# A change to a kernel

A Trainium2 kernel in raw Bass. Each change is traced through the code before it is run; then its result is given, and at the end why.

## The inputs

From the reference program:

~~~python
kernel_name = 'mk_vit_tower_d1_tok_img768_r4_ecd18a'
~~~

The reference program's inputs, by name, type and shape:

~~~text
x: float32 [2, 32, 128, 128]
L0_tok_conv_w: float32 [128, 32, 8, 8]
L0_tok_conv_b: float32 [128]
L0_tok_ln1_g: float32 [2, 128]
L0_tok_ln1_b: float32 [2, 128]
L0_tok_qkv_w: float32 [2, 128, 1536]
L0_tok_out_w: float32 [2, 512, 128]
L0_tok_out_b: float32 [2, 128]
L0_tok_ln2_g: float32 [2, 128]
L0_tok_ln2_b: float32 [2, 128]
L0_tok_ff1_w: float32 [2, 128, 512]
L0_tok_ff1_b: float32 [2, 512]
L0_tok_ff2_w: float32 [2, 512, 128]
L0_tok_ff2_b: float32 [2, 128]
L0_tok_lnf_g: float32 [128]
L0_tok_lnf_b: float32 [128]
L0_tok_head_w: float32 [128, 192]
L0_tok_head_b: float32 [192]
L0_attn_W_qkv: float32 [192, 576]
L0_attn_W_out: float32 [192, 192]
L0_attn_b_out: float32 [192]
L0_ffn_w_fc: float32 [768, 192]
L0_ffn_b_fc: float32 [768]
L0_ffn_w_proj: float32 [192, 768]
L0_ffn_b_proj: float32 [192]
L0_ffn_alpha_e: float32 [3]
L0_ffn_alpha_r: float32 [3]
~~~

## The kernel

This version passes the check below. Parts that the changes do not touch are left out, as marked.

~~~python
from contextlib import ExitStack
import numpy as np
import concourse.bass as bass
from concourse import mybir
F32 = mybir.dt.float32
F32R = mybir.dt.float32r
ALU = mybir.AluOpType
ACT = mybir.ActivationFunctionType
AX_X = mybir.AxisListType.X
P = 128
IMAGES, LAYERS = 2, 2
CHANNELS, SIDE, PATCH = 32, 128, 8
TOKENS = (SIDE // PATCH) ** 2
TILES = TOKENS // P
D = 128
KCONV = CHANNELS * PATCH * PATCH // P
HEADS, DH = 8, 64
INNER = HEADS * DH
PAIRS = INNER // P
FF = 512
FC = FF // P
# ... lines 22 to 27 stand in the diff
EMBED, RATIO = (96, 144, 192), (2, 3, 4)
MIX = len(EMBED) * len(RATIO)
SEG = 48
HSEG, ESEG = HMAX // SEG, E // SEG
EPS_LN, EPS_Z = 1e-5, 1e-6
STEPS = IMAGES * LAYERS
COL = {}
for _name, _n in (("conv_b", 1), ("ln1_g", LAYERS), ("ln1_b", LAYERS), ("ln2_g", LAYERS), ("ln2_b", LAYERS),
                  ("ff1_b", LAYERS * FC), ("lnf_g", 1), ("lnf_b", 1), ("b_fc", HC)):
    COL[_name] = (sum(n for _, n in COL.values()), _n)
NCOL = sum(n for _, n in COL.values())
# ... lines 39 to 43 left out
CONV_AT = (0, 1, 4, 8, 12, KCONV)
CONV_PIECES = len(CONV_AT) - 1
def build(nc, small, embed0, patches1, qkv_w, rest_w, rows, mix, fc_w, proj_w, head_w, aqkv_w, aout_w, out):
    with ExitStack() as ctx:
        def sb(name, shape, dt=F32):
            return ctx.enter_context(nc.sbuf_tensor(name, shape, dt))
        def sem(name):
            return ctx.enter_context(nc.semaphore(name))
        def sems(name):
            return [sem(f"{name}{i}") for i in range(IMAGES)]
        def per_image(name, shape):
# ... lines 55 to 83 stand in the diff
        headw = sb("headw", [P, E])
        aoutw = sb("aoutw", [EC, ECH, E])
# ... lines 86 to 94 stand in the diff
        fcb = sb("fcb", [P, HC])
        projb = sb("projb", [P, E])
# ... lines 97 to 100 left out
        def ff2w(l, c):
            at = PAIRS * D + FF + c * D
# ... lines 103 to 109 left out
        mv = per_image("mv", [P, TILES, 2])
        var = per_image("var", [P, TILES])
        rstd = per_image("rstd", [P, TILES])
# ... lines 113 to 119 stand in the diff
        rksum = per_image("rksum", [P, PAIRS])
        ktok = shared("ktok", [P, TILES, INNER])
        vtok = shared("vtok", [P, TILES, INNER])
# ... lines 123 to 126 left out
        qn = shared("qn", [P, TILES, INNER])
        qT = shared("qT", [P, TILES, INNER])
        ctxbd = shared("ctxbd", [P, PAIRS, P])
        cw = shared("cw", [P, PAIRS, D])
        hid = shared("hid", [P, FC, TOKENS])
# ... lines 132 to 146 stand in the diff
        SB_, CB = bank[6], bank[7]
        FF2, FF2_LAST = KB, VB
        HB = [KB[0], SB_]
        T3, T4 = [KB[1], KB[0]], [SB_, CB]
        FB = [[SB_, CB, KB[0]], [KB[0], KB[1], SB_]]
        loaded = {n: sem(f"loaded_{n}") for n in (
# ... lines 153 to 155 left out
        consts_set = sem("consts_set")
        alpha_ready = sem("alpha_ready")
        mix_psum = sem("mix_psum")
# ... lines 159 to 165 left out
        stats_done, mv_done, var_ready, rstd_ready, xn_ready, turned, yT_ready, yT_hi_ready, yT_lo_ready = (
            sems(n) for n in ("stats_done", "mv_done", "var_ready", "rstd_ready", "xn_ready", "turned", "yT_ready",
                              "yT_hi_ready", "yT_lo_ready"))
# ... lines 169 to 171 left out
        yT3_hi0_ready = sem("yT3_hi0_ready")
# ... lines 173 to 180 left out
        h_ready, hb_ready, h2_ready, outs_ready = (
            sems(n) for n in ("h_ready", "hb_ready", "h2_ready", "outs_ready"))
# ... lines 183 to 195 stand in the diff
            return 2 * l + 1
        LNF, LN3, LN4 = 2 * LAYERS, 2 * LAYERS + 1, 2 * LAYERS + 2
        block = ctx.enter_context(nc.Block())
        @block.sync
        def _(sp):
            half = KCONV // 2
            for j in range(CONV_PIECES):
                at = slice(CONV_AT[j], CONV_AT[j + 1])
# ... lines 204 to 229 left out
        def _(pe):
# ... lines 231 to 241 left out
            def weight_left(dst, left, right, low_ready, chunks=1, stages=("high", "low")):
                return split_product([(0, 0), (1, 0), (0, 1)], dst, left, right, low_ready, chunks, stages)
            def weight_right(dst, left, right, low_ready, chunks=1, stages=("high", "low")):
                return split_product([(0, 0), (0, 1), (1, 0)], dst, left, right, low_ready, chunks, stages)
# ... lines 246 to 261 left out
            def turn_norm(i, n, dst):
                pe.wait_ge(xn_ready[i], n + 1)
                for t in range(TILES):
# ... lines 265 to 272 stand in the diff
                pe.wait_ge(yT_hi_ready[i], LN1(l) + 1)
                for b in range(2):
                    for c in range(2):
                        at = INNER + (2 * b + c) * P
# ... lines 277 to 355 left out
                mm.then_inc(ff2_done[i], 1)
            def mix_fc_masks():
# ... lines 358 to 366 stand in the diff
                    mm = nc.tensor.matmul(KB[1][:, at:at + ESEG + 1], mask_h[:, c * P:(c + 1) * P], alpha_eseg[:],
                                          start=True, stop=True)
                mm.then_inc(mix_psum, 1)
            def head(i):
                pe.wait_ge(loaded["head"], 16)
                pe.wait_ge(yT_ready[i], LNF + 1)
                for t in range(TILES):
# ... lines 374 to 389 stand in the diff
                    pe.wait_ge(x_new[1], LAYERS)
                if i == 0:
                    pe.wait_ge(x_mid[1], LAYERS)
# ... lines 393 to 454 stand in the diff
                if i and first == 0:
                    pe.wait_ge(outs_ready[0], TILES)
                for c in range(first, last):
                    pe.wait_ge(hid3_ready, HC * i + c + 1)
# ... lines 459 to 503 left out
            turn_norm(1, LN2(1), QB[0])
            ff1(1, 1)
            turn_norm(0, LN3, T3)
# ... lines 507 to 531 stand in the diff
            for g in range(3):
                fc3(1, g)
            proj3(1, 0, HC)
        @block.vector
        def _(dve):
            def norm_stats(i, n, src, width, ready, count):
                dve.wait_ge(ready, count)
                for t in range(TILES):
                    nc.vector.bn_stats(stats[i][:, t, :], src[:, t, 0:width]).then_inc(stats_done[i], 1)
                for t in range(TILES):
                    dve.wait_ge(stats_done[i], TILES * n + t + 1)
                    nc.vector.bn_aggr(mv[i][:, t, :], stats[i][:, t, :]).then_inc(mv_done[i], 1)
                dve.wait_ge(mv_done[i], TILES * (n + 1))
                nc.vector.tensor_scalar(var[i][:], mv[i][:, :, 1], EPS_LN, None, ALU.add).then_inc(var_ready[i], 1)
            def norm_apply(i, n, src, width):
                dve.wait_ge(rstd_ready[i], n + 1)
                for t in range(TILES):
                    last = nc.vector.tensor_scalar(xn[i][:, t, 0:width], src[:, t, 0:width], mv[i][:, t, 0:1],
                                                   rstd[i][:, t:t + 1], ALU.subtract, ALU.mult)
                last.then_inc(xn_ready[i], 1)
            def norm_out_hi(i, n, bankof, g, b):
                dve.wait_ge(turned[i], n + 1)
                nc.vector.tensor_scalar(yT_hi[i][:], bankof[:, 0:TOKENS], g, b, ALU.mult,
                                        ALU.add).then_inc(yT_hi_ready[i], 1)
            def norm_out_lo(i, n):
                dve.wait_ge(yT_ready[i], n + 1)
                dve.wait_ge(yT_hi_ready[i], n + 1)
                nc.vector.tensor_tensor(yT_lo[i][:], yT[i][:], yT_hi[i][:].bitcast(F32),
# ... lines 560 to 572 stand in the diff
            def x_from_embedding(i, bankof):
                dve.wait_ge(emb_turned[i], 1)
# ... lines 575 to 621 left out
            def add_ff(l, i, banks):
                dve.wait_ge(ff2_done[i], l + 1)
                dve.wait_ge(xb_ready[i], 2 * l + 2)
                for t in range(TILES):
                    last = nc.vector.tensor_tensor(x[i][:, t, :], banks[t][:, 0:D], xb[i][:, t, :], ALU.add)
                last.then_inc(x_new[i], 1)
            def bias_row(name):
                return rows_sb[:, ROW[name]:ROW[name] + E].unsqueeze(1).to_broadcast([P, TILES, E])
            def h_from_head(i):
                dve.wait_ge(head_done, i + 1)
                dve.wait_ge(loaded["rows"], 16)
# ... lines 633 to 675 stand in the diff
                nc.vector.tensor_tensor(h[i][:].rearrange("p t e -> p (t e)"), VB[1][:, 0:TILES * E],
                                        hb[i][:].rearrange("p t e -> p (t e)"), ALU.add).then_inc(h2_ready[i], 1)
            def add_ff3(i):
                dve.wait_ge(hb_ready[i], 2)
                for t in range(TILES):
                    dve.wait_ge(proj_done, TILES * i + t + 1)
                    nc.vector.tensor_tensor(outs[i][:, t, :], QB[t][:, 0:E], hb[i][:, t, :],
                                            ALU.add).then_inc(outs_ready[i], 1)
# ... lines 684 to 689 stand in the diff
            nc.vector.tensor_scalar(alpha_mask_e[:], mask_e, alpha_e, alpha_r, ALU.mult, ALU.mult).then_inc(alpha_ready, 1)
            nc.vector.tensor_scalar(alpha_eseg[:, 0:ESEG], mask_eseg, alpha_e, alpha_r, ALU.mult, ALU.mult)
            nc.vector.tensor_scalar(alpha_eseg[:, ESEG:], ones[0:MIX, 0:1], alpha_e, alpha_r,
                                    ALU.mult, ALU.mult).then_inc(alpha_ready, 1)
            x_from_embedding(0, KB[1])
            norm_stats(0, LN1(0), x[0], D, x_ready[0], 1)
            def qkv0_low_part(n):
                at = slice((1, 0, 2)[n] * INNER, ((1, 0, 2)[n] + 1) * INNER)
# ... lines 698 to 745 left out
            norm_apply(0, LN3, h[0], E)
            norm_out3(0, LN3, T3)
            add_ff(1, 1, FF2_LAST)
# ... lines 749 to 780 stand in the diff
            norm_out3(1, LN4, T4)
            add_ff3(0)
            add_ff3(1)
        @block.scalar
        def _(act):
            def embedding_bias(i, bankof):
                act.wait_ge(conv_done, i + 1)
                nc.scalar.activation(embT[i][:], bankof[:, 0:TOKENS], ACT.Identity,
# ... lines 789 to 795 stand in the diff
                act.wait_ge(mix_psum, 2)
                nc.scalar.activation(proj_mix[:].rearrange("p c s -> p (c s)"), KB[1][:, 0:HC * (ESEG + 1)],
                                     ACT.Copy).then_inc(mix_copied, 1)
            def norm_out(i, n, bankof, g, b):
                act.wait_ge(turned[i], n + 1)
                if n != LNF:
                    act.wait_ge(yT_hi_ready[i], n + 1)
                nc.scalar.activation(yT[i][:], bankof[:, 0:TOKENS], ACT.Identity, bias=b,
# ... lines 804 to 815 stand in the diff
                for c in range(PAIRS):
# ... lines 817 to 820 left out
            def q_exp(l, i, t):
                act.wait_ge(qsub_ready[i], TILES * l + t + 1)
                nc.scalar.activation(q[i][:, t, :], q[i][:, t, :], ACT.Exp).then_inc(qexp_ready[i], 1)
# ... lines 824 to 835 left out
            def q_to_sbuf(l, i, t):
                act.wait_ge(q_turned[i], TILES * l + t + 1)
                nc.scalar.activation(qT[i][:, t, :], QB[t][:], ACT.Copy).then_inc(qT_odd_ready[i], 1)
            def gelu(l, i):
                for c in range(FC):
                    act.wait_ge(ff1_done[i], 2 * l + c // 2 + 1)
                    src = (SB_ if c < 2 else CB)
# ... lines 843 to 858 stand in the diff
                    act.wait_ge(fc_done, HC // 2 * i + hc // 2 + 1)
                    src = FB[i][hc // 2]
                    nc.scalar.activation(hid3[i][:, hc, :], src[:, (hc % 2) * TOKENS:(hc % 2 + 1) * TOKENS],
                                         ACT.Gelu_apprx_tanh, bias=fcb[:, hc:hc + 1]).then_inc(hid3_ready, 1)
            copy_fc_masks()
            act.wait_ge(loaded["small"], 16)
# ... lines 865 to 872 left out
            for s in range(STEPS):
# ... lines 874 to 902 left out
                if s == 0:
                    act.wait_ge(loaded["qkv1"], 16)
                    for third in (1, 0, 2):
                        at = slice(third * INNER, (third + 1) * INNER)
                        weight_high_part("qkv1", qkvw[1][:, at], qkvw_parts[1][0][:, at])
            copy_proj_masks()
            norm_out(1, LN2(1), QB[0], col("ln2_g", 1), col("ln2_b", 1))
            gelu(1, 1)
# ... lines 911 to 927 stand in the diff
        def _(pool):
# ... lines 929 to 931 left out
            def norm_out_lo(i, n):
                pool.wait_ge(yT_ready[i], n + 1)
                pool.wait_ge(yT_hi_ready[i], n + 1)
# ... lines 935 to 942 left out
            def normalise_q(l, i, t):
                pool.wait_ge(rqsum_ready[i], TILES * l + t + 1)
                nc.gpsimd.tensor_tensor(qn[i][:, t, :].rearrange("p (h d) -> p h d", h=HEADS),
                                        q[i][:, t, :].rearrange("p (h d) -> p h d", h=HEADS),
                                        rqsum[i][:, t, :].unsqueeze(2).to_broadcast([P, HEADS, DH]),
                                        ALU.mult).then_inc(qn_ready[i], 1)
            def add_bias3(i, which, row, ready):
                pool.wait_ge(ready, 1)
                nc.gpsimd.tensor_tensor(hb[i][:], h[i][:], row.unsqueeze(1).to_broadcast([P, TILES, E]),
                                        ALU.add).then_inc(hb_ready[i], 1)
# ... lines 953 to 966 stand in the diff
                for c in range(HC):
                    view = projw[:, c, :].rearrange("p (s n) -> p s n", n=SEG)
                    last = nc.gpsimd.tensor_tensor(view, view,
                                                   proj_mix[:, c, 0:ESEG].unsqueeze(2).to_broadcast([P, ESEG, SEG]),
                                                   ALU.mult)
                last.then_inc(mixed_weights, 1)
            def weight_low_part(name, n, raw, hi, lo):
                pool.wait_ge(split_hi[name], n)
                nc.gpsimd.tensor_tensor(lo, raw, hi.bitcast(F32), ALU.subtract).then_inc(split_lo[name], 1)
# ... lines 976 to 983 left out
            for s in range(STEPS):
# ... lines 985 to 1002 left out
                    add_bias(i, "out_b", l, x_new[i], l)
# ... lines 1004 to 1010 stand in the diff
                if s == 1:
# ... lines 1012 to 1016 left out
                if s == 0:
                    weight_low_part("ff1_0", 1, ff1w_all(0), ff1w_parts[0][0][:], ff1w_parts[0][1][:])
# ... lines 1019 to 1025 stand in the diff
            mix_proj()
            rsqrt(1, LN3)
            rsqrt(0, LN4)
            add_bias3(0, "b_proj", projb[:], h2_ready[0])
            add_bias3(1, "b_out", rows_sb[:, ROW["b_out"]:ROW["b_out"] + E], h_ready[1])
            rsqrt(1, LN4)
# ... lines 1032 to 1037 stand in the diff
    a = {k: np.asarray(v) for k, v in inputs.items()}
    T = "L0_tok_"
# ... lines 1040 to 1044 left out
    patches1 = _chunks(xt[1], P)
    cols = [a[T + "conv_b"][None]]
# ... lines 1047 to 1054 stand in the diff
    rest = [np.concatenate([_chunks(a[T + "out_w"][l], P).reshape(P, -1), a[T + "ff1_w"][l],
                            _chunks(a[T + "ff2_w"][l], P).reshape(P, -1)], axis=1) for l in range(LAYERS)]
    mask_h = np.array([[u < r * e for u in range(HMAX)] for e in EMBED for r in RATIO], np.float32)
    mask_e = np.array([[u < e for u in range(E)] for e in EMBED for r in RATIO], np.float32)
    alpha_e = np.repeat(a["L0_ffn_alpha_e"], len(RATIO))[:, None]
    alpha_r = np.tile(a["L0_ffn_alpha_r"], len(EMBED))[:, None]
# ... lines 1061 to 1069 stand in the diff
    nc = bacc.Bacc("TRN2", target_bir_lowering=False, num_devices=1)
    args = {k: nc.dram_tensor(f"in_{k}", v.shape, F32, kind="ExternalInput").ap() for k, v in host.items()}
# ... lines 1072 to 1076 left out
~~~

## The check

Each version is built for the chip and then run in the instruction-level simulator with its race detector on. The run must end, and the outputs must be finite and agree with the reference within bounds. A version can fail by a data race, a semaphore race, a deadlock, NaN or inf, wrong values, a read of memory that it has not written, or a refusal by the build. The simulator fills memory that was never written with NaN and refuses most reads of bytes that still belong to an earlier tile.

## Change 1, to the kernel above

~~~diff
--- before.py
+++ after.py
@@ -22,6 +22,9 @@
 E = 192
 EC = 96
 ECH = E // EC
+EA, EB = 128, 64
+HG = 6
+KVW = EC + HG
 H3, D3 = 12, 16
 HMAX = 768
 HC = HMAX // P
@@ -55,29 +58,29 @@
             return [sb(f"{name}{i}", shape) for i in range(IMAGES)]
         def shared(name, shape):
             return [sb(name, shape)] * IMAGES
-        small_sb = sb("small_sb", [P, P + EC + NCOL])
+        small_sb = sb("small_sb", [P, P + KVW + NCOL])
         ident = small_sb[:, 0:P]
-        headmask = small_sb[0:EC, P:P + EC]
+        headmask = small_sb[0:EC, P:P + KVW]
         def col(name, n=0, parts=P):
-            at = P + EC + COL[name][0] + n
+            at = P + KVW + COL[name][0] + n
             return small_sb[0:parts, at:at + 1]
         embed_sb = sb("embed_sb", [P, KCONV, D + TOKENS])
         patches1_sb = sb("patches1_sb", [P, KCONV, TOKENS])
         spare = embed_sb[:].rearrange("p c n -> p (c n)")
         qkvw = [sb("qkvw0", [P, 3 * INNER]), spare[:, 0:3 * INNER]]
-        aqkvw = spare[0:EC, 3 * INNER:3 * INNER + ECH * 3 * E].rearrange("p (c n) -> p c n", c=ECH)
+        aqkvw = spare[:, 3 * INNER:3 * INNER + ECH * 3 * E].rearrange("p (c n) -> p c n", c=ECH)
         fc_at = 3 * INNER + ECH * 3 * E
-        fcw_raw = spare[0:EC, fc_at:fc_at + ECH * HMAX].rearrange("p (c n) -> p c n", c=ECH)
+        fcw_raw = spare[:, fc_at:fc_at + ECH * HMAX].rearrange("p (c n) -> p c n", c=ECH)
         def parts(name, shape):
             return sb(f"{name}_hi", shape, F32R), sb(f"{name}_lo", shape, F32R)
         qkvw_parts = [parts(f"qkvw{l}", [P, 3 * INNER]) for l in range(LAYERS)]
         ff1w_parts = [parts(f"ff1w{l}", [P, FF]) for l in range(LAYERS)]
-        aqkvw_parts = parts("aqkvw", [EC, ECH, 3 * E])
-        fcw_parts = parts("fcw", [EC, ECH, HMAX])
+        aqkvw_parts = parts("aqkvw", [P, ECH, 3 * E])
+        fcw_parts = parts("fcw", [P, ECH, HMAX])
         restw = [sb(f"restw{l}", [P, PAIRS * D + FF + FC * D]) for l in range(LAYERS)]
         rows_sb = sb("rows_sb", [P, NROW])
-        mix_sb = sb("mix_sb", [MIX, HMAX + E + HSEG + ESEG + 2])
-        mix_at = np.cumsum([0, HMAX, E, HSEG, ESEG, 1, 1])
+        mix_sb = sb("mix_sb", [MIX, HMAX + E + EB + HSEG + ESEG + 2])
+        mix_at = np.cumsum([0, HMAX, E + EB, HSEG, ESEG, 1, 1])
         mask_h, mask_e, mask_hseg, mask_eseg, alpha_e, alpha_r = (
             mix_sb[:, int(a):int(b)] for a, b in zip(mix_at[:-1], mix_at[1:]))
         projw_raw = sb("projw_raw", [P, HC, E])
@@ -86,9 +89,9 @@
         ones = sb("ones", [P, E])
         minus_half = sb("minus_half", [P, TILES])
         alpha = sb("alpha", [MIX, P])
-        alpha_mask_e = sb("alpha_mask_e", [MIX, E])
+        alpha_mask_e = sb("alpha_mask_e", [MIX, E + EB])
         alpha_eseg = sb("alpha_eseg", [MIX, ESEG + 1])
-        fc_mix = sb("fc_mix", [EC, ECH, HSEG])
+        fc_mix = sb("fc_mix", [P, ECH, HSEG])
         proj_mix = sb("proj_mix", [P, HC, ESEG + 1])
         fcw = fcw_raw
         projw = projw_raw
@@ -113,7 +116,8 @@
         xn = per_image("xn", [P, TILES, E])
         yT = per_image("yT", [P, TOKENS])
         yT_hi, yT_lo = (list(z) for z in zip(*(parts(f"yT{i}", [P, TOKENS]) for i in range(IMAGES))))
-        yT3_hi, yT3_lo = (list(z) for z in zip(*(parts(f"yT3_{i}", [EC, ECH, TOKENS]) for i in range(IMAGES))))
+        yT3_hi, yT3_lo = (list(z) for z in zip(*(parts(f"yT3_{i}", [P, TOKENS]) for i in range(IMAGES))))
+        yT3_rest = [sb(f"yT3_rest{i}", [P, TOKENS], F32R) for i in range(IMAGES)]
         nkmax = per_image("nkmax", [P, PAIRS])
         kexp = shared("kexp", [P, PAIRS, TOKENS])
         ksum = per_image("ksum", [P, PAIRS])
@@ -132,15 +136,14 @@
         qk3m = [b[:, :, 0:2 * E] for b in q]
         qk3e = [b[:].rearrange("p c t -> p (c t)").rearrange("p (t n) -> p t n", t=TILES)[:, :, 0:2 * E] for b in kexp]
         qk3 = [b[:, :, 0:2 * E] for b in ktok]
-        v3 = [b[:, :, 0:E] for b in vtok]
-        qks3 = [b[:, :, 0:E] for b in qT]
-        qz3 = [b[:, :, 0:E] for b in qn]
+        v3 = per_image("v3", [P, TILES, ECH, KVW])
+        att3 = [b[:, :, 0:E] for b in qn]
         hid3 = [patches1_sb[:, HC * i:HC * (i + 1), :] for i in range(IMAGES)]
-        kv3 = per_image("kv3", [EC, ECH, EC])
+        kv3 = per_image("kv3", [EC, ECH, KVW])
         den3 = per_image("den3", [P, TILES, H3])
         z3 = per_image("z3", [P, TILES, H3])
-        qzT3 = per_image("qzT3", [EC, ECH, TOKENS])
-        cw3 = per_image("cw3", [EC, ECH, E])
+        qT3 = per_image("qT3", [EC, ECH, TOKENS])
+        attT3 = per_image("attT3", [EC, ECH, TOKENS])
         outs = per_image("outs", [P, TILES, E])
         bank = [ctx.enter_context(nc.psum_tensor(f"bank{i}", [P, 512], F32)) for i in range(8)]
         KB, QB, VB = bank[0:2], bank[2:4], bank[4:6]
@@ -183,13 +186,12 @@
         stored = sem("stored")
         head_done, qk3_done, v3_done, qk3m_ready, qk3e_ready, qk3_ready, v3_ready = (
             sem(n) for n in ("head_done", "qk3_done", "v3_done", "qk3m_ready", "qk3e_ready", "qk3_ready", "v3_ready"))
-        kv3_done, kv3_ready, qks3_ready, den3_sum, den3_ready, z3_ready, qz3_ready = (
-            sem(n) for n in ("kv3_done", "kv3_ready", "qks3_ready", "den3_sum", "den3_ready",
-                             "z3_ready", "qz3_ready"))
-        ksum3_done = sem("ksum3_done")
-        cw3_done, cw3_ready, qz3_turned, qzT3_ready, out3_done, fc_done, hid3_ready, proj_done = (
-            sem(n) for n in ("cw3_done", "cw3_ready", "qz3_turned", "qzT3_ready", "out3_done", "fc_done",
-                             "hid3_ready", "proj_done"))
+        kv3_done, kv3_ready, q3_turned, qT3_ready, num3_done, den3_ready, z3_ready, att3_ready = (
+            sem(n) for n in ("kv3_done", "kv3_ready", "q3_turned", "qT3_ready", "num3_done", "den3_ready",
+                             "z3_ready", "att3_ready"))
+        att3_turned, attT3_ready, out3_done, fc_done, hid3_ready, proj_done = (
+            sem(n) for n in ("att3_turned", "attT3_ready", "out3_done", "fc_done", "hid3_ready", "proj_done"))
+        lo_rest_cleared = sem("lo_rest_cleared")
         def LN1(l):
             return 2 * l
         def LN2(l):
@@ -265,8 +267,8 @@
                     if n <= LNF:
                         mm = nc.tensor.transpose(dst[:, t * P:(t + 1) * P], xn[i][:, t, 0:D], ident)
                     else:
-                        for c in range(ECH):
-                            mm = nc.tensor.transpose(dst[c][0:EC, t * P:(t + 1) * P], xn[i][:, t, c * EC:(c + 1) * EC], ident)
+                        mm = nc.tensor.transpose(dst[0][:, t * P:(t + 1) * P], xn[i][:, t, 0:EA], ident)
+                        mm = nc.tensor.transpose(dst[1][0:EB, t * P:(t + 1) * P], xn[i][:, t, EA:E], ident)
                 mm.then_inc(turned[i], 1)
             def qkv_k(l, i):
                 pe.wait_ge(split_lo[f"qkv{l}"], 1)
@@ -358,9 +360,9 @@
                 pe.wait_ge(loaded["mix"], 16)
                 pe.wait_ge(alpha_ready, 3)
                 for c in range(ECH):
-                    nc.tensor.matmul(SB_[0:EC, c * HSEG:(c + 1) * HSEG], alpha_mask_e[:, c * EC:(c + 1) * EC],
+                    nc.tensor.matmul(SB_[:, c * HSEG:(c + 1) * HSEG], alpha_mask_e[:, c * P:(c + 1) * P],
                                      mask_hseg, start=True, stop=True)
-                nc.tensor.matmul(SB_[:, 128:128 + E], alpha[:], mask_e, start=True, stop=True).then_inc(mix_psum, 1)
+                nc.tensor.matmul(SB_[:, 128:128 + E], alpha[:], mask_e[:, 0:E], start=True, stop=True).then_inc(mix_psum, 1)
             def mix_proj_masks():
                 for c in range(HC):
                     at = c * (ESEG + 1)
@@ -374,16 +376,26 @@
                     mm = nc.tensor.matmul(HB[i][:, t * E:(t + 1) * E], yT[i][:, t * P:(t + 1) * P], headw[:],
                                           start=True, stop=True)
                 mm.then_inc(head_done, 1)
+            def rows192_right(dst, i, t, n, at, stages, low_ready):
+                left_hi = yT3_hi[i][:, t * P:(t + 1) * P]
+                left_lo = yT3_lo[i][:, t * P:(t + 1) * P]
+                left_rest = yT3_rest[i][:, t * P:(t + 1) * P]
+                if "high" in stages:
+                    nc.tensor.matmul(dst, left_hi, aqkvw_parts[0][:, 0, at], start=True, stop=False)
+                    nc.tensor.matmul(dst, left_hi, aqkvw_parts[1][:, 0, at], start=False, stop=False)
+                if "low" in stages:
+                    pe.wait_ge(*low_ready)
+                    nc.tensor.matmul(dst, left_lo, aqkvw_parts[0][:, 0, at], start=False, stop=False)
+                    nc.tensor.matmul(dst, left_rest, aqkvw_parts[0][:, 1, at], start=False, stop=False)
+                    return nc.tensor.matmul(dst, left_rest, aqkvw_parts[1][:, 1, at], start=False, stop=True)
             def qkv3(i):
                 pe.wait_ge(split_lo["aqkv"], ECH)
-                pe.wait_ge(yT_hi_ready[i], LN3)
+                pe.wait_ge(lo_rest_cleared, 2)
                 pe.wait_ge(yT3_hi0_ready, i + 1)
                 for stage in ("high", "low"):
                     for t in range(TILES):
-                        mm = weight_right(QB[t][:, 0:2 * E],
-                                          lambda part, c: (yT3_hi, yT3_lo)[part][i][:, c, t * P:(t + 1) * P],
-                                          lambda part, c: aqkvw_parts[part][:, c, 0:2 * E],
-                                          (yT_lo_ready[i], LN3), ECH, stages=(stage,))
+                        mm = rows192_right(QB[t][:, 0:2 * E], i, t, LN3, slice(0, 2 * E), (stage,),
+                                           (yT_lo_ready[i], LN3))
                         if stage == "low":
                             mm.then_inc(qk3_done, 1)
                 if i == 0:
@@ -393,62 +405,66 @@
                 else:
                     pe.wait_ge(h2_ready[0], 1)
                 for t in range(TILES):
-                    weight_right(VB[t][:, 0:E],
-                                 lambda part, c: (yT3_hi, yT3_lo)[part][i][:, c, t * P:(t + 1) * P],
-                                 lambda part, c: aqkvw_parts[part][:, c, 2 * E:3 * E],
-                                 (yT_lo_ready[i], LN3), ECH).then_inc(v3_done, 1)
-            def k3_over_tokens(i):
+                    rows192_right(VB[t][:, 0:E], i, t, LN3, slice(2 * E, 3 * E), ("high", "low"),
+                                  (yT_lo_ready[i], LN3)).then_inc(v3_done, 1)
+            def context3(i):
                 pe.wait_ge(qk3_ready, TILES * i + TILES)
-                for t in range(TILES):
-                    nc.tensor.matmul(KB[1][:, 0:E], ones[:, 0:P], qk3[i][:, t, E:2 * E],
-                                     start=(t == 0), stop=False)
-                nc.tensor.matmul(KB[1][:, 0:E], ones[0:1, 0:P], ones[0:1, 0:E],
-                                 start=False, stop=True).then_inc(ksum3_done, 1)
-            def context3(i):
                 pe.wait_ge(v3_ready, TILES * i + TILES)
+                pe.wait_ge(consts_set, 5)
                 for c in range(ECH):
                     for t in range(TILES):
-                        mm = nc.tensor.matmul(KB[0][0:EC, c * EC:(c + 1) * EC], v3[i][:, t, c * EC:(c + 1) * EC],
-                                              qk3[i][:, t, E + c * EC:E + (c + 1) * EC],
+                        mm = nc.tensor.matmul(KB[0][0:EC, c * KVW:(c + 1) * KVW],
+                                              qk3[i][:, t, E + c * EC:E + (c + 1) * EC], v3[i][:, t, c, :],
                                               start=(t == 0), stop=(t == TILES - 1))
                 mm.then_inc(kv3_done, 1)
-            def context_out3(i):
-                pe.wait_ge(loaded["aout"], 16)
-                pe.wait_ge(kv3_ready, i + 1)
-                for c in range(ECH):
-                    mm = nc.tensor.matmul(VB[0][0:EC, c * E:(c + 1) * E], kv3[i][:, c, :], aoutw[:, c, :],
-                                          start=True, stop=True)
-                mm.then_inc(cw3_done, 1)
             def turn_q3(i):
-                pe.wait_ge(qz3_ready, i + 1)
+                pe.wait_ge(qk3_ready, TILES * i + TILES)
                 for t in range(TILES):
                     for c in range(ECH):
                         at = c * TOKENS + t * P
-                        mm = nc.tensor.transpose(QB[0][0:EC, at:at + P], qz3[i][:, t, c * EC:(c + 1) * EC], ident)
-                mm.then_inc(qz3_turned, 1)
+                        mm = nc.tensor.transpose(QB[0][0:EC, at:at + P], qk3[i][:, t, c * EC:(c + 1) * EC], ident)
+                mm.then_inc(q3_turned, 1)
+            def numerators3(i):
+                pe.wait_ge(kv3_ready, 2 * (i + 1))
+                pe.wait_ge(qT3_ready, i + 1)
+                for t in range(TILES):
+                    for c in range(ECH):
+                        at = (t * ECH + c) * KVW
+                        mm = nc.tensor.matmul(KB[1][:, at:at + KVW], qT3[i][:, c, t * P:(t + 1) * P], kv3[i][:, c, :],
+                                              start=True, stop=True)
+                mm.then_inc(num3_done, 1)
+            def turn_att3(i):
+                pe.wait_ge(att3_ready, i + 1)
+                for t in range(TILES):
+                    for c in range(ECH):
+                        at = c * TOKENS + t * P
+                        mm = nc.tensor.transpose(VB[0][0:EC, at:at + P], att3[i][:, t, c * EC:(c + 1) * EC], ident)
+                mm.then_inc(att3_turned, 1)
             def attend3(i, t):
                 if t == 0:
-                    pe.wait_ge(cw3_ready, i + 1)
-                    pe.wait_ge(qzT3_ready, i + 1)
+                    pe.wait_ge(loaded["aout"], 16)
+                    pe.wait_ge(attT3_ready, i + 1)
                 for c in range(ECH):
-                    mm = nc.tensor.matmul(VB[1][:, t * E:(t + 1) * E], qzT3[i][:, c, t * P:(t + 1) * P],
-                                          cw3[i][:, c, :], start=(c == 0), stop=(c == ECH - 1))
+                    mm = nc.tensor.matmul(VB[1][:, t * E:(t + 1) * E], attT3[i][:, c, t * P:(t + 1) * P],
+                                          aoutw[:, c, :], start=(c == 0), stop=(c == ECH - 1))
                 if t == TILES - 1:
                     mm.then_inc(out3_done, 1)
             def fc3(i, g):
                 if g == 0:
                     pe.wait_ge(split_lo["fc"], ECH)
-                    pe.wait_ge(yT_hi_ready[i], LN4)
                     pe.wait_ge(yT3_hi0_ready, IMAGES + i + 1)
-                if g == 0 and i == 0:
-                    pe.wait_ge(yT_lo_ready[i], LN4)
                 dst = FB[i][g]
                 for j in range(2):
                     hc = 2 * g + j
-                    mm = weight_left(dst[:, j * TOKENS:(j + 1) * TOKENS],
-                                     lambda part, c: fcw_parts[part][:, c, hc * P:(hc + 1) * P],
-                                     lambda part, c: (yT3_hi, yT3_lo)[part][i][:, c, :],
-                                     (yT_lo_ready[i], LN4), ECH)
+                    at = slice(hc * P, (hc + 1) * P)
+                    out_ = dst[:, j * TOKENS:(j + 1) * TOKENS]
+                    nc.tensor.matmul(out_, fcw_parts[0][:, 0, at], yT3_hi[i][:], start=True, stop=False)
+                    nc.tensor.matmul(out_, fcw_parts[1][:, 0, at], yT3_hi[i][:], start=False, stop=False)
+                    if g == 0 and j == 0:
+                        pe.wait_ge(yT_lo_ready[i], LN4)
+                    nc.tensor.matmul(out_, fcw_parts[0][:, 0, at], yT3_lo[i][:], start=False, stop=False)
+                    nc.tensor.matmul(out_, fcw_parts[0][:, 1, at], yT3_rest[i][:], start=False, stop=False)
+                    mm = nc.tensor.matmul(out_, fcw_parts[1][:, 1, at], yT3_rest[i][:], start=False, stop=True)
                 mm.then_inc(fc_done, 1)
             def proj3(i, first, last):
                 pe.wait_ge(mixed_weights, 2)
@@ -507,25 +523,25 @@
             ff2(1, 1, FF2_LAST)
             qkv3(0)
             turn_norm(1, LNF, CB)
-            k3_over_tokens(0)
+            turn_q3(0)
+            context3(0)
             head(1)
-            context3(0)
-            turn_q3(0)
-            context_out3(0)
-            attend3(0, 0)
+            numerators3(0)
             turn_norm(1, LN3, T3)
-            attend3(0, 1)
+            turn_att3(0)
+            for t in range(TILES):
+                attend3(0, t)
             qkv3(1)
             turn_norm(0, LN4, T4)
-            k3_over_tokens(1)
+            turn_q3(1)
             context3(1)
             fc3(0, 0)
-            context_out3(1)
-            turn_q3(1)
+            numerators3(1)
             fc3(0, 1)
+            turn_att3(1)
+            fc3(0, 2)
             for t in range(TILES):
                 attend3(1, t)
-            fc3(0, 2)
             proj3(0, 0, 4)
             turn_norm(1, LN4, T4)
             proj3(0, 4, HC)
@@ -560,13 +576,13 @@
                                         ALU.subtract).then_inc(yT_lo_ready[i], 1)
             def norm_out3(i, n, banks):
                 dve.wait_ge(turned[i], n + 1)
-                nc.vector.tensor_copy(yT3_hi[i][:, 0, :], banks[0][0:EC, 0:TOKENS]).then_inc(yT3_hi0_ready, 1)
+                nc.vector.tensor_copy(yT3_hi[i][:], banks[0][:, 0:TOKENS]).then_inc(yT3_hi0_ready, 1)
                 dve.wait_ge(yT3_hi0_ready, IMAGES * (n - LN3) + i + 1)
-                nc.vector.tensor_tensor(yT3_lo[i][:, 0, :], banks[0][0:EC, 0:TOKENS], yT3_hi[i][:, 0, :].bitcast(F32),
+                nc.vector.tensor_tensor(yT3_lo[i][:], banks[0][:, 0:TOKENS], yT3_hi[i][:].bitcast(F32),
                                         ALU.subtract)
                 dve.wait_ge(yT_hi_ready[i], n)
-                nc.vector.tensor_tensor(yT3_lo[i][:, 1, :], banks[1][0:EC, 0:TOKENS], yT3_hi[i][:, 1, :].bitcast(F32),
-                                        ALU.subtract).then_inc(yT_lo_ready[i], 1)
+                nc.vector.tensor_tensor(yT3_rest[i][EB:P, :], banks[1][0:EB, 0:TOKENS],
+                                        yT3_rest[i][0:EB, :].bitcast(F32), ALU.subtract).then_inc(yT_lo_ready[i], 1)
             def weight_low_part(name, n, raw, hi, lo):
                 dve.wait_ge(split_hi[name], n)
                 nc.vector.tensor_tensor(lo, raw, hi.bitcast(F32), ALU.subtract).then_inc(split_lo[name], 1)
@@ -633,43 +649,43 @@
                 nc.vector.tensor_tensor(h[i][:], HB[i][:, 0:TILES * E].rearrange("p (t e) -> p t e", t=TILES),
                                         bias_row("head_b"), ALU.add).then_inc(h_ready[i], 1)
             def phi3_min(i, t):
-                dve.wait_ge(qk3_done, TILES * i + t + 1)
-                nc.vector.tensor_scalar(qk3m[i][:, t, :], QB[t][:, 0:2 * E], 0.0, None,
+                dve.wait_ge(qk3e_ready, TILES * i + t + 1)
+                nc.vector.tensor_scalar(qk3m[i][:, t, :], qk3e[i][:, t, :], 1.0, None,
                                         ALU.min).then_inc(qk3m_ready, 1)
-            def phi3_sum(i, t):
-                dve.wait_ge(qk3e_ready, TILES * i + t + 1)
-                nc.vector.scalar_tensor_tensor(out=qk3[i][:, t, :], in0=QB[t][:, 0:2 * E], scalar=0.0,
-                                               in1=qk3e[i][:, t, :], op0=ALU.max, op1=ALU.add).then_inc(qk3_ready, 1)
-            def q3_times_k_sum(i):
-                dve.wait_ge(ksum3_done, i + 1)
-                nc.vector.tensor_tensor(qks3[i], qk3[i][:, :, 0:E],
-                                        KB[1][:, 0:E].unsqueeze(1).to_broadcast([P, TILES, E]),
-                                        ALU.mult).then_inc(qks3_ready, 1)
-            def k3_denominator(i):
-                dve.wait_ge(qks3_ready, i + 1)
-                nc.vector.tensor_reduce(den3[i][:],
-                                        qks3[i].rearrange("p t (h d) -> p t h d", d=D3),
-                                        AX_X, ALU.add).then_inc(den3_sum, 1)
+            def phi3_max(i, t):
+                dve.wait_ge(qk3m_ready, TILES * i + t + 1)
+                nc.vector.scalar_tensor_tensor(out=qk3[i][:, t, :], in0=QB[t][:, 0:2 * E], scalar=1.0,
+                                               in1=qk3m[i][:, t, :], op0=ALU.add, op1=ALU.max).then_inc(qk3_ready, 1)
+            def kv3_masked(i):
+                dve.wait_ge(kv3_done, i + 1)
+                kv = KB[0][0:EC, 0:ECH * KVW].rearrange("p (c e) -> p c e", c=ECH)
+                nc.vector.tensor_tensor(kv3[i][:, :, 0:EC], kv[:, :, 0:EC],
+                                        headmask[:, 0:EC].unsqueeze(1).to_broadcast([EC, ECH, EC]),
+                                        ALU.mult).then_inc(kv3_ready, 1)
+                nc.vector.scalar_tensor_tensor(out=kv3[i][:, :, EC:KVW], in0=kv[:, :, EC:KVW], scalar=1.0,
+                                               in1=headmask[:, EC:KVW].unsqueeze(1).to_broadcast([EC, ECH, HG]),
+                                               op0=ALU.add, op1=ALU.mult).then_inc(kv3_ready, 1)
+            def num3(i):
+                return KB[1][:, 0:TILES * ECH * KVW].rearrange("p (n e) -> p n e", e=KVW)
             def z3_from_denominator(i):
-                dve.wait_ge(den3_sum, i + 1)
-                nc.vector.tensor_scalar(den3[i][:], den3[i][:], EPS_Z, None, ALU.add).then_inc(den3_ready, 1)
+                dve.wait_ge(num3_done, i + 1)
+                nc.vector.tensor_scalar(den3[i][:].rearrange("p t (c h) -> p (t c) h", c=ECH), num3(i)[:, :, EC:KVW],
+                                        EPS_Z, None, ALU.add).then_inc(den3_ready, 1)
                 dve.wait_ge(den3_ready, i + 1)
                 nc.vector.reciprocal(z3[i][:], den3[i][:]).then_inc(z3_ready, 1)
             def z3_apply(i):
                 dve.wait_ge(z3_ready, i + 1)
-                nc.vector.tensor_tensor(qz3[i].rearrange("p t (h d) -> p t h d", d=D3), qk3_q(i),
-                                        z3[i][:].unsqueeze(3).to_broadcast([P, TILES, H3, D3]), ALU.mult).then_inc(qz3_ready, 1)
-            def qk3_q(i):
-                return qk3[i][:, :, 0:E].rearrange("p t (h d) -> p t h d", d=D3)
-            def kv3_masked(i):
-                dve.wait_ge(kv3_done, i + 1)
-                nc.vector.tensor_tensor(kv3[i][:], KB[0][0:EC, 0:ECH * EC].rearrange("p (c e) -> p c e", c=ECH),
-                                        headmask.unsqueeze(1).to_broadcast([EC, ECH, EC]),
-                                        ALU.mult).then_inc(kv3_ready, 1)
+                for t in range(TILES):
+                    last = nc.vector.tensor_tensor(
+                        att3[i][:, t, :].rearrange("p (c h d) -> p c h d", c=ECH, d=D3),
+                        num3(i)[:, ECH * t:ECH * (t + 1), 0:EC].rearrange("p c (h d) -> p c h d", d=D3),
+                        z3[i][:, t, :].rearrange("p (c h) -> p c h", c=ECH).unsqueeze(3).to_broadcast([P, ECH, HG, D3]),
+                        ALU.mult)
+                last.then_inc(att3_ready, 1)
             def q3_to_sbuf(i):
-                dve.wait_ge(qz3_turned, i + 1)
-                nc.vector.tensor_copy(qzT3[i][:].rearrange("p c t -> p (c t)"),
-                                      QB[0][0:EC, 0:ECH * TOKENS]).then_inc(qzT3_ready, 1)
+                dve.wait_ge(q3_turned, i + 1)
+                nc.vector.tensor_copy(qT3[i][:].rearrange("p c t -> p (c t)"),
+                                      QB[0][0:EC, 0:ECH * TOKENS]).then_inc(qT3_ready, 1)
             def add_attention3(i):
                 dve.wait_ge(out3_done, i + 1)
                 dve.wait_ge(hb_ready[i], 1)
@@ -684,6 +700,10 @@
             nc.vector.memset(ones[:], 1.0).then_inc(consts_set, 1)
             nc.vector.memset(minus_half[:], -0.5).then_inc(consts_set, 1)
             nc.vector.memset(ctxbd[0][:], 0.0).then_inc(consts_set, 1)
+            for i in range(IMAGES):
+                nc.vector.memset(v3[i][:, :, :, EC:KVW], 1.0).then_inc(consts_set, 1)
+            nc.vector.memset(aqkvw_parts[1][EB:P, 1, :].bitcast(F32), 0.0).then_inc(lo_rest_cleared, 1)
+            nc.vector.memset(fcw_parts[1][EB:P, 1, :].bitcast(F32), 0.0).then_inc(lo_rest_cleared, 1)
             dve.wait_ge(loaded["mix"], 16)
             dve.wait_ge(consts_set, 1)
             nc.vector.tensor_scalar(alpha[:], ones[0:MIX, 0:P], alpha_e, alpha_r, ALU.mult, ALU.mult).then_inc(alpha_ready, 1)
@@ -749,32 +769,25 @@
             norm_stats(1, LNF, x[1], D, x_new[1], LAYERS)
             for t in range(TILES):
                 phi3_min(0, t)
+                phi3_max(0, t)
             norm_apply(1, LNF, x[1], D)
-            for t in range(TILES):
-                phi3_sum(0, t)
-            q3_times_k_sum(0)
-            k3_denominator(0)
+            kv3_masked(0)
             h_from_head(1)
+            norm_stats(1, LN3, h[1], E, h_ready[1], 1)
             z3_from_denominator(0)
             z3_apply(0)
-            kv3_masked(0)
-            norm_stats(1, LN3, h[1], E, h_ready[1], 1)
             norm_apply(1, LN3, h[1], E)
             norm_out3(1, LN3, T3)
             add_attention3(0)
             norm_stats(0, LN4, h[0], E, h2_ready[0], 1)
             for t in range(TILES):
                 phi3_min(1, t)
+                phi3_max(1, t)
             norm_apply(0, LN4, h[0], E)
-            for t in range(TILES):
-                phi3_sum(1, t)
             norm_out3(0, LN4, T4)
-            q3_times_k_sum(1)
-            k3_denominator(1)
             kv3_masked(1)
             z3_from_denominator(1)
             z3_apply(1)
-            q3_to_sbuf(1)
             add_attention3(1)
             norm_stats(1, LN4, h[1], E, h2_ready[1], 1)
             norm_apply(1, LN4, h[1], E)
@@ -789,7 +802,7 @@
                                      bias=col("conv_b")).then_inc(embT_ready[i], 1)
             def copy_fc_masks():
                 act.wait_ge(mix_psum, 1)
-                nc.scalar.activation(fc_mix[:].rearrange("p c s -> p (c s)"), SB_[0:EC, 0:ECH * HSEG],
+                nc.scalar.activation(fc_mix[:].rearrange("p c s -> p (c s)"), SB_[:, 0:ECH * HSEG],
                                      ACT.Copy).then_inc(mix_copied, 1)
                 nc.scalar.activation(projb[:], SB_[:, 128:128 + E], ACT.Copy).then_inc(mix_copied, 1)
             def copy_proj_masks():
@@ -804,12 +817,12 @@
                                      scale=g).then_inc(yT_ready[i], 1)
             def norm_out3_hi1(i, n, banks):
                 act.wait_ge(turned[i], n + 1)
-                nc.scalar.activation(yT3_hi[i][:, 1, :], banks[1][0:EC, 0:TOKENS],
+                nc.scalar.activation(yT3_rest[i][0:EB, :], banks[1][0:EB, 0:TOKENS],
                                      ACT.Copy).then_inc(yT_hi_ready[i], 1)
             def q3_to_sbuf(i):
-                act.wait_ge(qz3_turned, i + 1)
-                nc.scalar.activation(qzT3[i][:].rearrange("p c t -> p (c t)"),
-                                     QB[0][0:EC, 0:ECH * TOKENS], ACT.Copy).then_inc(qzT3_ready, 1)
+                act.wait_ge(q3_turned, i + 1)
+                nc.scalar.activation(qT3[i][:].rearrange("p c t -> p (c t)"),
+                                     QB[0][0:EC, 0:ECH * TOKENS], ACT.Copy).then_inc(qT3_ready, 1)
             def weight_high_part(name, raw, hi):
                 nc.scalar.activation(hi, raw, ACT.Copy).then_inc(split_hi[name], 1)
             def k_exp(l, i):
@@ -843,16 +856,17 @@
                     nc.scalar.activation(hid[i][:, c, :], src[:, (c % 2) * TOKENS:(c % 2 + 1) * TOKENS], ACT.Gelu,
                                          bias=col("ff1_b", l * FC + c)).then_inc(hid_ready[i], 1)
             def phi3_exp(i, t):
-                act.wait_ge(qk3m_ready, TILES * i + t + 1)
-                nc.scalar.activation(qk3e[i][:, t, :], qk3m[i][:, t, :], ACT.Exp).then_inc(qk3e_ready, 1)
+                act.wait_ge(qk3_done, TILES * i + t + 1)
+                nc.scalar.activation(qk3e[i][:, t, :], QB[t][:, 0:2 * E], ACT.Exp).then_inc(qk3e_ready, 1)
             def v3_to_sbuf(i):
                 for t in range(TILES):
                     act.wait_ge(v3_done, TILES * i + t + 1)
-                    nc.scalar.activation(v3[i][:, t, :], VB[t][:, 0:E], ACT.Copy).then_inc(v3_ready, 1)
-            def context3_to_sbuf(i):
-                act.wait_ge(cw3_done, i + 1)
-                nc.scalar.activation(cw3[i][:].rearrange("p c e -> p (c e)"), VB[0][0:EC, 0:ECH * E],
-                                     ACT.Copy).then_inc(cw3_ready, 1)
+                    nc.scalar.activation(v3[i][:, t, :, 0:EC], VB[t][:, 0:E].rearrange("p (c e) -> p c e", c=ECH),
+                                         ACT.Copy).then_inc(v3_ready, 1)
+            def att3_to_sbuf(i):
+                act.wait_ge(att3_turned, i + 1)
+                nc.scalar.activation(attT3[i][:].rearrange("p c t -> p (c t)"), VB[0][0:EC, 0:ECH * TOKENS],
+                                     ACT.Copy).then_inc(attT3_ready, 1)
             def gelu3(i, first, last):
                 act.wait_ge(mixed_weights, 1)
                 for hc in range(first, last):
@@ -911,17 +925,19 @@
             norm_out3_hi1(0, LN3, T3)
             for t in range(TILES):
                 phi3_exp(0, t)
+            v3_to_sbuf(0)
             norm_out(1, LNF, CB, col("lnf_g"), col("lnf_b"))
-            v3_to_sbuf(0)
             q3_to_sbuf(0)
-            context3_to_sbuf(0)
             norm_out3_hi1(1, LN3, T3)
+            att3_to_sbuf(0)
             for t in range(TILES):
                 phi3_exp(1, t)
             v3_to_sbuf(1)
             norm_out3_hi1(0, LN4, T4)
-            context3_to_sbuf(1)
-            gelu3(0, 0, HC)
+            q3_to_sbuf(1)
+            gelu3(0, 0, 4)
+            att3_to_sbuf(1)
+            gelu3(0, 4, HC)
             norm_out3_hi1(1, LN4, T4)
             gelu3(1, 0, HC)
         @block.gpsimd
@@ -953,14 +969,14 @@
             def mix_biases():
                 pool.wait_ge(mix_copied, 3)
                 pool.wait_ge(loaded["rows"], 16)
-                b_fc = small_sb[:, P + EC + COL["b_fc"][0]:P + EC + COL["b_fc"][0] + HC]
+                b_fc = small_sb[:, P + KVW + COL["b_fc"][0]:P + KVW + COL["b_fc"][0] + HC]
                 nc.gpsimd.tensor_tensor(fcb[:], proj_mix[:, :, ESEG], b_fc, ALU.mult)
                 nc.gpsimd.tensor_tensor(projb[:], projb[:], rows_sb[:, ROW["b_proj"]:ROW["b_proj"] + E],
                                         ALU.mult).then_inc(mixed_weights, 1)
             def mix_fc(c):
                 pool.wait_ge(loaded["fc"], 16)
                 view = fcw[:, c, :].rearrange("p (s n) -> p s n", n=SEG)
-                nc.gpsimd.tensor_tensor(view, view, fc_mix[:, c, :].unsqueeze(2).to_broadcast([EC, HSEG, SEG]),
+                nc.gpsimd.tensor_tensor(view, view, fc_mix[:, c, :].unsqueeze(2).to_broadcast([P, HSEG, SEG]),
                                         ALU.mult).then_inc(fc_mixed, 1)
             def mix_proj():
                 pool.wait_ge(loaded["proj"], 16)
@@ -1004,7 +1020,7 @@
                 if s == 1:
                     qkv1_low_part(1)
                 if s == 3:
-                    weight_low_part("aqkv", 1, aqkvw[:, 1, :], aqkvw_parts[0][:, 1, :], aqkvw_parts[1][:, 1, :])
+                    weight_low_part("aqkv", 1, aqkvw[0:EB, 1, :], aqkvw_parts[0][0:EB, 1, :], aqkvw_parts[1][0:EB, 1, :])
                 if s == 2:
                     mix_fc(0)
                 rsqrt(1 - i, LN1((s + 1) // 2))
@@ -1019,7 +1035,7 @@
             rsqrt(1, LN2(1))
             rsqrt(0, LN3)
             add_bias(1, "ff2_b", 1, x_mid[1], LAYERS)
-            weight_low_part("fc", 2, fcw[:, 1, :], fcw_parts[0][:, 1, :], fcw_parts[1][:, 1, :])
+            weight_low_part("fc", 2, fcw[0:EB, 1, :], fcw_parts[0][0:EB, 1, :], fcw_parts[1][0:EB, 1, :])
             rsqrt(1, LNF)
             add_bias3(0, "b_out", rows_sb[:, ROW["b_out"]:ROW["b_out"] + E], h_ready[0])
             mix_biases()
@@ -1032,6 +1048,8 @@
             add_bias3(1, "b_proj", projb[:], h2_ready[1])
 def _chunks(w, rows):
     return np.ascontiguousarray(w.reshape(w.shape[0] // rows, rows, w.shape[1]).transpose(1, 0, 2))
+def _rows192(w):
+    return np.stack([w[0:EA], np.concatenate([w[EA:E], w[EA:E]])], axis=1)
 def kernel(**inputs):
     import concourse.bacc as bacc
     from concourse.bass_utils import run_bass_kernel_spmd
@@ -1047,8 +1065,9 @@
     cols += [a[T + n] for n in ("ln1_g", "ln1_b", "ln2_g", "ln2_b")]
     cols += [a[T + "ff1_b"].reshape(LAYERS * FC, P), a[T + "lnf_g"][None], a[T + "lnf_b"][None],
              a["L0_ffn_b_fc"].reshape(HC, P)]
-    headmask = np.zeros((P, EC), np.float32)
-    headmask[:EC] = np.kron(np.eye(EC // D3, dtype=np.float32), np.ones((D3, D3), np.float32))
+    headmask = np.zeros((P, KVW), np.float32)
+    headmask[:EC, :EC] = np.kron(np.eye(HG, dtype=np.float32), np.ones((D3, D3), np.float32))
+    headmask[:EC, EC:] = np.kron(np.eye(HG, dtype=np.float32), np.ones((D3, 1), np.float32))
     small = np.concatenate([np.eye(P, dtype=np.float32), headmask, np.concatenate(cols).T], axis=1)
     rows = np.concatenate([a[T + "out_b"].reshape(-1), a[T + "ff2_b"].reshape(-1), a[T + "head_b"],
                            a["L0_attn_b_out"], a["L0_ffn_b_proj"]])[None]
@@ -1061,9 +1080,9 @@
     host = {
         "small": small, "embed0": embed0, "patches1": patches1,
         "qkv_w": a[T + "qkv_w"], "rest_w": np.stack(rest), "rows": rows,
-        "mix": np.concatenate([mask_h, mask_e, mask_h[:, ::SEG], mask_e[:, ::SEG], alpha_e, alpha_r], axis=1),
-        "fc_w": _chunks(a["L0_ffn_w_fc"].T, EC), "proj_w": _chunks(a["L0_ffn_w_proj"].T, P),
-        "head_w": a[T + "head_w"], "aqkv_w": _chunks(a["L0_attn_W_qkv"], EC),
+        "mix": np.concatenate([mask_h, mask_e, mask_e[:, EA:], mask_h[:, ::SEG], mask_e[:, ::SEG], alpha_e, alpha_r], axis=1),
+        "fc_w": _rows192(a["L0_ffn_w_fc"].T), "proj_w": _chunks(a["L0_ffn_w_proj"].T, P),
+        "head_w": a[T + "head_w"], "aqkv_w": _rows192(a["L0_attn_W_qkv"]),
         "aout_w": _chunks(a["L0_attn_W_out"], EC),
     }
     host = {k: np.ascontiguousarray(v) for k, v in host.items()}
~~~

### Trace

1. Hunks in order.
- Constants: EA=128, EB=64, HG=6, KVW=102.
- Buffers: small_sb and headmask widen. aqkvw, fcw_raw and their parts go to 128 partitions. mix_sb, alpha_mask_e and fc_mix grow.
- yT3_hi and yT3_lo become [P, TOKENS], and yT3_rest is new. v3 gets its own memory, att3 aliases qn, kv3 is 102 wide, qT3 and attT3 are new, and cw3 is gone.
- Semaphores: q3_turned, qT3_ready, num3_done, att3_ready, att3_turned, attT3_ready and lo_rest_cleared are added. The ksum3, qks3, cw3 and qz3 families are gone.
- PE: turn_norm splits 128+64. mix_fc_masks, rows192_right/qkv3, context3, turn_q3, numerators3 (KB[1]), turn_att3 (VB[0]), attend3 (VB[1]) and fc3 (waits moved) change, and so does the issue order.
- DVE: norm_out3, phi3_min/max, kv3_masked, z3 and the memsets change, with a new order.
- ACT: phi3_exp, v3_to_sbuf and att3_to_sbuf change, with a new order.
- Pool: the low parts cover rows 0:EB. Host: _rows192, mix and headmask change.

2. Does the host layout match the slices? mix_at is 0, 768, 1024, 1040, 1044, 1045, 1046. The host joins mask_h 768, mask_e 192, mask_e[:, EA:] 64, then 16, 4, 1, 1, so the columns agree. `alpha_mask_e[:, c * P:(c + 1) * P]` at c=1 takes 128:256, which is columns 128:192 twice. That matches the doubled rows of `_rows192`. small is 128 + 102 + NCOL on both sides.

3. Does the folded product hold? left_rest is [hi; lo] of rows 128..191. Against parts[0][:, 1] = [W; W] it gives hi·Whi + lo·Whi. Against parts[1][:, 1] = [Wlo; 0] it gives hi·Wlo. The zeros come from the two memsets, and `pe.wait_ge(lo_rest_cleared, 2)` precedes the first use. The lines writing the high parts are left out.

4. Is the DVE write to `yT3_rest[i][EB:P, :]` legal? in0 is PSUM partitions 0:64, in1 is SBUF partitions 0:64, and the output starts at 64. There is one PSUM tensor input and one SBUF tensor input, so the two-SBUF-inputs hazard does not apply. The ACT half is waited for by `dve.wait_ge(yT_hi_ready[i], n)`. LNF adds no high increment, so LN3 brings the count to 5 = n. PE meets that half through yT_lo_ready.

5. Is the feature map preserved? max(x+1, min(exp x, 1)) gives x+1 for x>0 and exp x for x<0, equal to the old sum. For the denominator, v3's ones columns give the sum of k, `scalar=1.0 ... ALU.add` replaces the old ones row, and the mask keeps one head. kv3 is k rows by v columns, and qT3 as the stationary operand contracts over k. The attention values agree.

6. v3's tail columns: consts_set counts 3 + 2 = 5, and context3 waits for 5. ACT writes only 0:EC. Every byte read is written.

7. Bank KB[1], image 0: numerators3(0) fills 408 columns, then turn_norm(1, LN3, T3) overwrites KB[1] and KB[0]. That turn waits for xn_ready[1] from norm_apply(1, LN3), which DVE issues after z3_apply(0) and kv3_masked(0). DVE is a strict FIFO, so the numerators have been read by then.

8. QB[0] and VB: turn_q3 waits for both qk3_ready counts, which follow the ACT and DVE reads. qkv3(1) overwrites QB[0] after numerators3(0) waited for qT3_ready. It overwrites VB[1] after `pe.wait_ge(h2_ready[0], 1)` and VB[0] after attT3_ready. Shared kexp: phi3_exp(1, t) waits for qk3_done 3 and 4, issued after PE saw qk3_ready 2. No overlap arises.

9. Deadlock? PE runs qkv3(0), turn_norm(1, LNF), turn_q3(0), context3(0), head(1), numerators3(0). DVE runs phi3(0), norm_apply(1, LNF), kv3_masked(0), h_from_head(1), norm_stats, z3(0). ACT runs exp, v3, norm_out, q3_to_sbuf(0). Each wait points to something issued earlier in this mesh. The image 1 half interleaves in the same way, so no cycle appears.

10. fc3(0, 0) and its bank. `FB = [[SB_, CB, KB[0]], ...]`, so dst = SB_. `T4 = [SB_, CB]`, so turn_norm(0, LN4, T4) has just left the transposed rows in SB_. What orders the reads of SB_ before the new matmuls? DVE's norm_out3(0, LN4, T4) reads it twice: `tensor_copy(yT3_hi[i][:], banks[0]...)`, which increments yT3_hi0_ready to 3, then `tensor_tensor(yT3_lo[i][:], banks[0][:, 0:TOKENS], ...)`. The second is first covered by yT_lo_ready[0] reaching LN4 = 6.

11. The PE side. The old text had `if g == 0 and i == 0: pe.wait_ge(yT_lo_ready[i], LN4)` before any matmul. The new text waits for split_lo["fc"] and `yT3_hi0_ready, IMAGES + i + 1` = 3, then issues `nc.tensor.matmul(out_, fcw_parts[0][:, 0, at], yT3_hi[i][:], start=True, stop=False)` into SB_[:, 0:256]. yT_lo_ready is waited for only after two such matmuls. The copy's increment releases PE and the DVE tensor_tensor together.

12. Does another wait order them? Between turn_norm(0, LN4, T4) and fc3(0, 0), PE waits for qk3_ready 4 and v3_ready 4, plus constants. phi3_max(1) precedes norm_out3(0, LN4) on DVE, and v3_to_sbuf(1) precedes norm_out3_hi1(0, LN4) on ACT. The printed Pool increment of split_lo["fc"] comes earlier than rsqrt(1, LNF). The left-out DVE lines all precede norm_out3(0, LN4). kv3_ready for image 1 is waited for only in numerators3(1), after fc3(0, 0). No edge exists. The PSUM page of the Trainium skill says a TensorE write and a VectorE read of one bank and quadrant at once is a collision. Here they even touch the same columns, and yT3_lo could be formed from product values.

13. Remaining places. For i=1, FB[1][0] = KB[0] is outside T4. The removed yT_hi_ready wait also ordered gelu3(0)'s read of KB[0], but proj3(0, 4, HC) waits for hid3_ready 6 before fc3(1, 0). FB[1][2] = SB_ comes after the yT_lo_ready wait at g=0. CB in fc3(0, 1) is likewise covered. SBUF grows by roughly 3 KiB net, and the total cannot be formed from the printed lines.

14. Weighing: layout, arithmetic, counts and waiting order hold. The one open place is the early start=True matmul of fc3(0, 0) into SB_, unordered with DVE's second read of T4[0]. The race detector should report it on any schedule, since no semaphore path links the two. A data race on PSUM bank SB_ is forecast.

Verdict before the run: it fails with a data race (chance of passing: 4 in 100).

### Result

The version failed with a data race.

~~~text
PsumBankConflict: PSUM bank conflict (core 0): PE WRITE(bank6) and the earlier DVE READ(bank6) both use PSUM bank 6, partitions 0-31, and nothing orders them: the earlier instruction is DVE instruction #217 and engine PE is only synchronized with DVE instructions through #216.
Prior Instruction I-1311 : DVE TensorTensor wait:S[yT3_hi0_ready]>=3 out=[dt.float32r@yT3_0_lo_set:[[256, 128], [1, 256]]] in=[dt.float32@bank6_set:[[512, 128], [1, 256]], dt.float32@yT3_0_hi_set:[[256, 128], [1, 256]]] op=AluOpType.subtract 
Current Instruction I-775 :  PE Matmult wait:S[yT3_hi0_ready]>=3 out=[dt.float32@bank6_set:[[512, 128], [1, 256]]] in=[dt.float32r@yT3_0_hi_set:[[256, 128], [1, 256]], dt.float32r@fcw_hi_set:[[1536, 128], [1, 128]]] start_tensor_calc=True stop_tensor_calc=False tile_size=(128, 128) tile_position=(0, 0) 
~~~

## Trying a fix

Steps 10 to 12 found it. Bank6 is SB_; DVE #217 is the subtract of norm_out3(0, LN4, T4), PE's I-775 the first matmul of fc3(0, 0). Both wait for yT3_hi0_ready>=3, reaching only DVE #216. PE needs yT_lo_ready[0] at LN4 before writing.

~~~diff
--- before.py
+++ after.py
@@ -454,4 +454,6 @@
                     pe.wait_ge(split_lo["fc"], ECH)
                     pe.wait_ge(yT3_hi0_ready, IMAGES + i + 1)
+                if g == 0 and i == 0:
+                    pe.wait_ge(yT_lo_ready[i], LN4)
                 dst = FB[i][g]
                 for j in range(2):
~~~

The increment of yT_lo_ready[0] to 6 follows both SB_ reads and the CB reads on DVE, so every matmul of fc3(0, 0) comes after them. Image 1 keeps its early start, since FB[1][0] is KB[0]. The same wait already stood two matmuls later and its producers need only earlier PE work, so no deadlock arises. Counts and space stay. The remaining risk is a fault hidden until now, in the later banks or the left-out high-part lines. Chance of passing: 88 in 100.

The patched version passed the check.

The pass confirms that the restored wait orders `fc3(0, 0)` behind DVE's reads of `SB_`; the patched version was not run on a chip. It cures the fault and undoes only the moved wait for image 0. What it gives up is the overlap of image 0's first two matmuls with the low-part subtraction. The inner wait for `LN4` is now redundant for image 0. A separate increment on the first subtraction in `norm_out3`, with a wait for it before the first matmul of `fc3(0, 0)`, would be another place to mend (not run).

## Why change 1 failed

The rule that decides the case is in the message and in the Trainium skill's PSUM page: accesses to one bank and quadrant by two engines must be ordered. Before the change, the wait for `yT_lo_ready` at the head of image 0's first `fc3` call protected `SB_` as well as the low operand. By that page an overlap on a chip raises PSUM_COLLISION and mostly gives the reader wrong data, so a chip run can be harmed (not run).

The trace in hindsight. Steps 10 to 12 decided it: bank, second read, shared count and missing edge hold. Step 3 left the high-part writers to lines not printed, and step 12 inferred the place of left-out DVE lines from their position in the stream. The pass of the patched version supports, in the simulator, the closed doubts on the folded 192-row product, the `yT3_rest` partition shift, the new denominator, bank reuse, deadlock and space. The pass also agrees with step 13, by which `proj3(0, 4, HC)` orders the read of `KB[0]` before `fc3(1, 0)`.

To carry over. When a wait is moved later to let the first matmuls start early, check whether it also guarded the destination PSUM bank against an earlier reader, not only the operand it is named for. A semaphore raised by the first of two reads of a bank does not cover the second.
